# A change to a kernel

A Trainium2 kernel in Tile. Each change is traced through the code before it is run; then its result is given, and at the end why.

## The inputs

From the reference program:

~~~python
kernel_name = 'mk_cond_resid_d2_seqx_1024_8a9c8b'
def setup_inputs(seed: int = 0):
    np.random.seed(seed)
    _w = jnp.asarray
    def _rec_inputs():
        import jax
        import jax.numpy as jnp
        _rk = jax.random.key(seed)
        x = -0.000125 + 0.9999 * jax.random.normal(jax.random.fold_in(_rk, 1), (64, 256, 1024), jnp.float32)
        _lenS = 256 - jax.random.randint(jax.random.fold_in(_rk, 7), (64,), 0, max(1, 256 // 4) + 1, jnp.int32)
        _lenS2 = 256 - jax.random.randint(jax.random.fold_in(_rk, 8), (64,), 0, max(1, 256 // 4) + 1, jnp.int32)
        cond_1024 = (-0.00493535 + 1.00056 * jax.random.normal(jax.random.fold_in(_rk, 11), (64, 1024), jnp.float32))
        return x, cond_1024
    x, cond_1024 = _rec_inputs()
    def _L0_cond_setup():
        import jax, jax.numpy as jnp
        import numpy as np
        N, T, D, H = (64, 512, 1024, 1024)
        key = jax.random.key(seed)
        k1, k2, k3, k4 = jax.random.split(key, 4)
        x = jax.random.normal(k1, (N, T, D), dtype=jnp.float32)
        h0 = jax.random.normal(k2, (N, H), dtype=jnp.float32)
        Wx = jax.random.normal(k3, (D, H), dtype=jnp.float32) / np.sqrt(D)
        Wh = jax.random.normal(k4, (H, H), dtype=jnp.float32) / np.sqrt(H)
        b = jnp.zeros((H,), dtype=jnp.float32)
        return {'x': x, 'h0': h0, 'Wx': Wx, 'Wh': Wh, 'b': b}
    _L0_cond_all = _L0_cond_setup()
    _L0_cond_in = {k: v for k, v in _L0_cond_all.items() if k in ('Wx', 'Wh', 'b', )}
    del _L0_cond_all
    def _L1_cond_setup():
        import jax, jax.numpy as jnp
        import numpy as np
        INV_SQRT2 = 0.7071067811865476
        key = jax.random.key(seed)
        k1, k2, k3, k4 = jax.random.split(key, 4)
        B, N, d = (8, 4096, 1024)
        scale = 1.0 / np.sqrt(d)
        return {'v': jax.random.normal(k1, (B, N, d), dtype=jnp.float32), 'q_pool': jax.random.normal(k2, (B, d), dtype=jnp.float32), 'W1': jax.random.normal(k3, (d, d), dtype=jnp.float32) * scale, 'b1': jnp.zeros((d,), dtype=jnp.float32), 'W2': jax.random.normal(k4, (d, d), dtype=jnp.float32) * scale, 'b2': jnp.zeros((d,), dtype=jnp.float32)}
    _L1_cond_all = _L1_cond_setup()
    _L1_cond_in = {k: v for k, v in _L1_cond_all.items() if k in ('W1', 'b1', 'W2', 'b2', )}
    del _L1_cond_all
    return {
        "x": x,
        "cond_1024": cond_1024,
        "L0_cond_Wx": _L0_cond_in["Wx"],
        "L0_cond_Wh": _L0_cond_in["Wh"],
        "L0_cond_b": _L0_cond_in["b"],
        "L1_cond_W1": _L1_cond_in["W1"],
        "L1_cond_b1": _L1_cond_in["b1"],
        "L1_cond_W2": _L1_cond_in["W2"],
        "L1_cond_b2": _L1_cond_in["b2"],
    }
~~~

## The kernel

This version passes the check below.

~~~python
from contextlib import ExitStack
import numpy as np
import concourse.bacc as bacc
import concourse.bass as bass
import concourse.tile as tile
from concourse import mybir
from concourse._compat import with_exitstack
from concourse.bass_utils import run_bass_kernel_spmd
F32 = mybir.dt.float32
F32R = mybir.dt.float32r
I32 = mybir.dt.int32
BF16 = mybir.dt.bfloat16
AF = mybir.ActivationFunctionType
ALU = mybir.AluOpType
N, T, D = 64, 256, 1024
P = 128
R = 32
Q = P // R
B = D // P
G = N // R
F = D // Q
W = G * F
E = F // 2
KB = B // 2
S = 2
M = 3
NP = T // S
HALF = 512
HIGH = -(1 << 12)
UP = float(1 << 12)
DOWN = 1.0 / UP
WARM = 6
LATE = 3
AHEAD = 2
ALONE = LATE + B + 1
RINGS = 1024
@with_exitstack
def tile_cond_resid(
    ctx: ExitStack,
    tc: tile.TileContext,
    xT: bass.AP,
    xN: bass.AP,
    condT: bass.AP,
    wx: bass.AP,
    wh: bass.AP,
    w1T: bass.AP,
    w2T: bass.AP,
    b: bass.AP,
    b1: bass.AP,
    b2: bass.AP,
    yT: bass.AP,
):
    nc = tc.nc
    const = ctx.enter_context(tc.tile_pool(name="const", bufs=1))
    wpool = ctx.enter_context(tc.tile_pool(name="weights", bufs=B))
    slabs = ctx.enter_context(tc.tile_pool(name="slabs", bufs=AHEAD + 4))
    split = ctx.enter_context(tc.tile_pool(name="split", bufs=1))
    xwpool = ctx.enter_context(tc.tile_pool(name="xw", bufs=3))
    work = ctx.enter_context(tc.tile_pool(name="work", bufs=2))
    sums = ctx.enter_context(tc.tile_pool(name="sums", bufs=1))
    dram = ctx.enter_context(tc.tile_pool(name="dram", bufs=2, space=bass.MemoryType.DRAM))
    one_pool = ctx.enter_context(tc.tile_pool(name="acc1", bufs=1, space=bass.MemoryType.PSUM))
    pairs = {}
    def slab(name: str):
        return slabs.tile([P, D], F32, tag="slab", name=name)
    def load_x(i: int):
        pairs[i] = slab(f"x{i}")
        return nc.sync.dma_start(out=pairs[i], in_=xT[i])
    def high_bits(v, name: str):
        t = split.tile([P, D], I32, tag="high", name=name)
        nc.vector.tensor_scalar(out=t, in0=v.bitcast(I32), scalar1=HIGH, scalar2=None, op0=ALU.bitwise_and)
        return t[:].bitcast(F32)
    def sums_tile(name: str):
        return wpool.tile([P, D], F32, tag="t", bufs=3 * KB // 2, name=name)
    def load_weight(k: int):
        raw = sums_tile(f"wx{k}") if k < 3 * KB // 2 else slab(f"wx{k}")
        (nc.sync if k else nc.scalar).dma_start(out=raw, in_=wx[k])
        return raw
    def split_weight(raw, k: int) -> list:
        w0 = high_bits(raw[:], f"wx_high{k}")
        three = [wpool.tile([P, D], F32R, tag=f"wx{i}", name=f"wx{i}_{k}") for i in range(3)]
        nc.scalar.copy(three[0], w0)
        nc.vector.tensor_sub(three[1], raw, w0)
        w1 = three[1][:].bitcast(F32)
        nc.vector.scalar_tensor_tensor(out=three[2], in0=w1, scalar=-UP, in1=w0, op0=ALU.mult, op1=ALU.add)
        nc.scalar.activation(three[1], w1, AF.Copy, scale=UP)
        return three
    def load_bias(v: bass.AP, pool, tag: str, name: str):
        t = pool.tile([P, G, F], F32, tag=tag, name=name)
        for q in range(Q):
            for g in range(G):
                nc.sync.dma_start(out=t[q * R : (q + 1) * R, g, :], in_=v[q : q + 1, :].broadcast_to((R, F)))
        return t[:].rearrange("p g f -> p (g f)")
    def halves(w):
        v = w[:].rearrange("p (q c e) -> p c q e", q=Q, c=2)
        return v[:, 0], v[:, 1]
    class StrassenWeight:
        def __init__(self, raw: list):
            b11, b12, b21, b22 = ([halves(v)[c] for v in raw[r * KB : (r + 1) * KB]] for r in range(2) for c in range(2))
            self.b12 = b12
            self.sides = {1: b11, 2: b21, 3: b22, 7: b12}
        def new(self, i: int, a: list, b: list) -> None:
            out = self.sides[i] = []
            for k in range(KB):
                if k % 2 == 0:
                    two = sums_tile(f"t{i}_{k}")[:].rearrange("p (k q e) -> p k q e", k=2, q=Q)
                out.append(two[:, k % 2])
                nc.vector.tensor_sub(out[k], a[k], b[k])
        def first(self) -> None:
            self.new(5, self.b12, self.sides[1])
        def second(self) -> None:
            self.new(6, self.sides[3], self.sides[5])
        def third(self) -> None:
            b = self.sides
            for k in range(KB):
                nc.vector.tensor_sub(self.b12[k], b[3][k], self.b12[k])
        def fourth(self) -> None:
            self.new(4, self.sides[2], self.sides[6])
    def strassen_product(out, a, i: int, first: bool = False) -> None:
        for k in range(KB):
            for q in range(Q):
                nc.tensor.matmul(
                    out=out[q * R : (q + 1) * R],
                    lhsT=a[:, k * R : (k + 1) * R],
                    rhs=wh_s.sides[i][k][:, q],
                    start=first and k == 0,
                    stop=k == KB - 1,
                    skip_group_check=True,
                    tile_position=(0, q * R),
                )
    def plain_product(ps, vT, w, k: int, of=None, start: bool = True, stop: bool = True) -> None:
        for g in range(G):
            col = of(g) if of else (g * B + k) * R
            for q in range(Q):
                nc.tensor.matmul(
                    out=ps[q * R : (q + 1) * R, g * F : (g + 1) * F],
                    lhsT=vT[:, col : col + R],
                    rhs=w[:, q * F : (q + 1) * F],
                    start=start and k == 0 and g == 0,
                    stop=stop and k == B - 1,
                    skip_group_check=True,
                    tile_position=(0, q * R),
                )
    def strassen_sides(hT, t: int):
        a11, a12, a21, a22 = (hT[:, i * E : (i + 1) * E] for i in range(4))
        s = sums.tile([P, 4, E], F32, tag="s", name=f"s{t}")
        nc.vector.tensor_add(s[:, 0], a21, a22)
        nc.vector.tensor_sub(s[:, 2], a11, a21)
        nc.vector.tensor_sub(s[:, 1], s[:, 0], a11)
        nc.vector.tensor_sub(s[:, 3], a12, s[:, 1])
        return {1: a11, 2: a12, 3: s[:, 3], 4: a22, 5: s[:, 0], 6: s[:, 1], 7: s[:, 2]}
    def flat(v):
        return v[:].rearrange("p i e -> p (i e)")
    def put(xw, t: int):
        acc = bank("acc", f"acc{t}")
        nc.scalar.copy(acc, flat(xw))
        return acc
    def h_product(acc, a: dict, t: int):
        m16, m57 = (bank(f"m{i}", f"m{i}_{t}") for i in (16, 57))
        m16, m5, m7 = m16[:, :E], m57[:, :E], m57[:, E : 2 * E]
        part = [acc[:, i * E : (i + 1) * E] for i in range(3)]
        y = sums.tile([P, 4, E], F32, tag="y", name=f"y{t}")
        u = sums.tile([P, E], F32, tag="u", name=f"u{t}")
        strassen_product(m16, a[1], 1, True)
        nc.scalar.copy(y[:, 0], m16)
        strassen_product(part[0], a[2], 2) if t != S else None
        strassen_product(m5, a[5], 5, True)
        strassen_product(m16, a[6], 6)
        nc.scalar.copy(u, m16)
        strassen_product(m7, a[7], 7)
        strassen_product(part[0], a[2], 2) if t == S else None
        if t == 1:
            for k in range(B - 2, B):
                gate_block(k)
        nc.vector.tensor_add(
            y[:, 1:3], m57[:, : 2 * E].rearrange("p (i e) -> p i e", i=2), u[:].unsqueeze(1).broadcast_to((P, 2, E))
        )
        nc.vector.tensor_add(y[:, 3], m7, y[:, 1])
        strassen_product(part[2], a[4], 4)
        strassen_product(part[1], a[3], 3)
        h = work.tile([P, W], F32, tag="h", bufs=1, name=f"h{t}")
        nc.vector.tensor_add(h, acc, flat(y))
        return h
    def bank(tag: str, name: str):
        return one_pool.tile([P, HALF], F32, tag=tag, name=name)
    def x_matmul(acc, v, which: int, h: int, k: int, start=False, stop=False) -> None:
        nc.tensor.matmul(
            out=acc[h],
            lhsT=v[:, k * P : (k + 1) * P],
            rhs=wx_s[k][which][:, h * HALF : (h + 1) * HALF],
            start=start and k == 0,
            stop=stop and k == B - 1,
        )
    class XWork:
        def __init__(self, i: int):
            self.i, x = i, pairs[i]
            self.high = high_bits(x[:], f"x_high{i}")
        def split(self) -> None:
            self.low()
            self.difference()
        def low(self) -> None:
            i, x = self.i, pairs[self.i]
            self.x1 = split.tile([P, D], F32R, tag="x1", name=f"x1_{i}")
            nc.vector.tensor_sub(self.x1, x, self.high)
        def difference(self) -> None:
            i = self.i
            self.x2 = split.tile([P, D], F32R, tag="x2", name=f"x2_{i}")
            nc.vector.scalar_tensor_tensor(
                out=self.x2, in0=self.high, scalar=1.0 + DOWN, in1=pairs[i], op0=ALU.mult, op1=ALU.subtract
            )
        def cast(self) -> None:
            self.x0 = split.tile([P, D], F32R, tag="x0", name=f"x0_{self.i}")
            nc.scalar.copy(self.x0, self.high)
        def begin(self) -> None:
            self.mixed = [bank(f"mixed{h}", f"mixed{h}_{self.i}") for h in range(2)]
            self.main = [bank(f"main{h}", f"main{h}_{self.i}") for h in range(2)]
        def take_mixed(self) -> None:
            self.sum = split.tile([P, D], F32, tag="sum", name=f"sum_{self.i}")
            for h in range(2):
                s = self.sum[:, h * HALF : (h + 1) * HALF]
                nc.scalar.activation(s, self.mixed[h], AF.Copy, scale=-1.0)
                nc.gpsimd.tensor_add(s, s, b_row[:, h * HALF : (h + 1) * HALF])
        def block(self, k: int) -> None:
            for h in range(2):
                x_matmul(self.main, self.x0, 0, h, k, start=True)
            for h in range(2):
                x_matmul(self.mixed, self.x2, 2, h, k, True, True)
            for h in range(2):
                x_matmul(self.main, self.x1, 1, h, k, stop=True)
        def whole(self) -> None:
            self.begin()
            for h in range(2):
                for k in range(B):
                    x_matmul(self.mixed, self.x2, 2, h, k, True, True)
            for h in range(2):
                for k in range(B):
                    x_matmul(self.main, self.x1, 1, h, k, start=True)
            for h in range(2):
                for k in range(B):
                    x_matmul(self.main, self.x0, 0, h, k, stop=True)
        def first(self) -> None:
            self.cast()
            self.begin()
            def low() -> None:
                for k in range(B):
                    x_matmul(self.main, self.x1, 1, 0, k, start=True)
            low() if self.i == 2 else None
            for h in range(2):
                for k in range(B):
                    x_matmul(self.mixed, self.x2, 2, h, k, True, True)
            self.take_mixed()
            low() if self.i > 2 else None
        def second(self) -> None:
            for k in range(B):
                x_matmul(self.main, self.x1, 1, 1, k, start=True)
            for h in range(2):
                for k in range(B):
                    x_matmul(self.main, self.x0, 0, h, k, stop=True)
        def finish(self) -> list:
            for h in range(2):
                self.finish_half(h)
            return self.relay()
        def finish_half(self, h: int) -> None:
            v = self.sum[:, h * HALF : (h + 1) * HALF]
            nc.vector.scalar_tensor_tensor(
                out=v, in0=self.main[h], scalar=1.0 + DOWN, in1=v, op0=ALU.mult, op1=ALU.add
            )
        def relay(self) -> list:
            return self.reload(self.store()[0])
        def store(self):
            d = dram.tile([P, D], F32, tag="sum_d", name=f"sum_d{self.i}")
            return d, nc.sync.dma_start(out=d, in_=self.sum)
        def reload(self, d, late: bool = False) -> list:
            d = d[:].rearrange("(s g m) (q f) -> s q m g f", s=S, g=G, q=Q)
            xw = []
            for s in range(S):
                name = f"xw{self.i * S + s}"
                if late and (self.i * S + s) % 4 == 3:
                    t = const.tile([P, 4, E], F32, tag="h0T", name=name)
                else:
                    t = xwpool.tile([P, 4, E], F32, tag="xw", name=name)
                for q in range(Q):
                    nc.sync.dma_start(
                        out=t[q * R : (q + 1) * R].rearrange("m (g c) e -> m g (c e)", g=G), in_=d[s, q]
                    )
                xw.append(t)
            return xw
    h0T = const.tile([P, W], F32, tag="h0T", name="h0T")
    b_row = const.tile([P, D], F32, tag="b_row", name="b_row")
    wx_raw = [load_weight(0)]
    pairs[0] = slab("x0")
    for part in (slice(0, 2 * P), slice(2 * P, D)):
        nc.sync.dma_start(out=pairs[0][:, part], in_=xT[0][:, part])
        if part.start == 0:
            wx_raw.append(load_weight(1))
    load_x(1)
    wx_raw += [load_weight(k) for k in range(2, B)]
    nc.sync.dma_start(out=h0T, in_=condT)
    wx_s, wh_raw = [], []
    for k in range(B):
        wh_raw.append(wpool.tile([P, D], F32, tag="wh", name=f"wh_{k}"))
        nc.sync.dma_start(out=wh_raw[k], in_=wh[k])
    b_n = load_bias(b.rearrange("o (q f) -> (o q) f", q=Q), xwpool, "xw", "b_n")
    nc.sync.dma_start(out=b_row, in_=b.broadcast_to((P, D)))
    load_x(2)
    ctx.enter_context(tc.manual_schedule(engines={mybir.EngineType.PE}))
    in_order = ExitStack()
    in_order.enter_context(tc.manual_schedule(engines={mybir.EngineType.DVE, mybir.EngineType.Activation}))
    idle = const.tile([P, W], BF16, tag="spare", name="idle")
    nc.vector.memset(idle, 0.0)
    for _ in range(WARM):
        nc.tensor.matmul(out=bank("m16", "unused"), lhsT=idle[:, :P], rhs=idle, start=True, stop=True)
    acc, acc1, gate_ps = bank("acc", "acc0"), bank("m57", "acc1_raw"), bank("gate", "gate_ps1")
    def x_block(k: int) -> None:
        for s, ps in enumerate((acc, acc1)):
            plain_product(ps, pairs[0], wx_raw[k], k, lambda g: (k * S + s) * N + g * R, stop=s == 1)
    def h_block(k: int) -> None:
        plain_product(acc, h0T, wh_raw[k], k, start=False)
    w1 = []
    def load_w1(k: int) -> None:
        w1.append(sums_tile(f"w1_{k}") if k < 3 * KB // 2 else slab(f"w1_{k}"))
        nc.sync.dma_start(out=w1[k], in_=w1T[k])
    def split_block(k: int) -> None:
        wx_s.append(split_weight(wx_raw[k], k))
    def gate_block(k: int) -> None:
        plain_product(gate_ps, h0T, w1[k], k)
    for k in range(B):
        x_block(k)
        split_block(k)
        if k == 0:
            now = XWork(1)
            now.split()
            now.cast()
            now.begin()
        if k in (3, 5):
            now.block(k // 4)
    for k in range(B):
        load_w1(k)
    for k in range(B):
        h_block(k)
    b1_n = load_bias(b1, const, "spare", "b1_n")
    def gate_hidden(z):
        tc.keep_in_program_order(nc.vector.tensor_add(z, gate_ps, z))
        s = work.tile([P, W], F32, tag="h", bufs=1, name="s1")
        nc.scalar.activation(s, z, AF.Sigmoid)
        nc.vector.tensor_mul(s, s, z)
        g1T = const.tile([P, W], F32, tag="factor", name="g1T")
        nc.vector.transpose(g1T, s)
        return g1T
    def gate_factor(z):
        nc.vector.tensor_add(z, gate_ps, z)
        nc.scalar.activation(z, z, AF.Sigmoid)
        factor = const.tile([P, W], F32, tag="factor", name="factor")
        nc.vector.transpose(factor, z)
        nc.vector.tensor_scalar_add(factor, factor, 2.0)
        return factor
    def blocks(v):
        return v[:].rearrange("p (g b m) -> p g b m", g=G, b=B)
    def x_step(t: int):
        x = pairs[t // S][:].rearrange("p (b s g m) -> p s g b m", b=B, s=S, g=G)
        return x[:, t % S]
    def of_step(x, s: int):
        return x[:].rearrange("p (b s g m) -> p s g b m", b=B, s=S, g=G)[:, s]
    def scale(x, s: int) -> None:
        nc.gpsimd.tensor_mul(of_step(x, s), of_step(x, s), blocks(factor))
    h = work.tile([P, W], F32, tag="h", bufs=1, name="h0")
    nc.vector.tensor_add(h, acc, b_n)
    kept, again, factor = [], [], None
    for t in range(ALONE):
        i, s = divmod(t, S)
        if s == 0 and t:
            xw = xw_next
        if t:
            h = h_product(acc, sides, t)
        hT = work.tile([P, W], F32, tag="hT", name=f"hT{t}")
        nc.scalar.activation(h, h, AF.Tanh)
        nc.vector.transpose(hT, h)
        sides = strassen_sides(hT, t)
        if t == 0:
            acc = bank("acc", "acc1")
            nc.vector.tensor_add(acc, acc1, b_n)
            for k in range(2, B):
                if k == B - 1:
                    for j in range(4):
                        gate_block(j)
                now.block(k)
            now.take_mixed()
            for k in range(4, B - 2):
                gate_block(k)
            later = XWork(2)
            wh_s = StrassenWeight(wh_raw)
            wh_s.first()
            wh_s.second()
            wh_s.third()
            wh_s.fourth()
            xw_next = now.finish()
            later.split()
        elif s == 0:
            acc = put(xw[1], t + 1)
            now.second()
            later = XWork(i + 2)
            later.split()
            xw_next = now.finish()
        if s == 1 and t + 1 < ALONE:
            now = later
            now.first()
            acc = put(xw_next[0], t + 1)
        if t == 1:
            in_order.close()
        if t == 2:
            g1T = gate_hidden(b1_n)
            b2_n = load_bias(b2, const, "h0T", "b2_n")
        x = pairs[i]
        if t == 0:
            hT0 = hT
        elif t == 1:
            for r, v in enumerate((hT0, hT)):
                tc.keep_in_program_order(nc.gpsimd.tensor_add(of_step(x, r), of_step(x, r), blocks(v)))
        elif t + 1 < ALONE:
            nc.gpsimd.tensor_add(of_step(x, s), of_step(x, s), blocks(hT))
        if LATE <= t < LATE + B:
            k = t - LATE
            if k == 0:
                gate_ps = bank("gate", "gate_ps2")
            w2 = slab(f"w2_{k}")
            nc.sync.dma_start(out=w2, in_=w2T[k])
            plain_product(gate_ps, g1T, w2, k)
            if k == B - 1:
                factor = gate_factor(b2_n)
        if t + 1 == ALONE:
            break
        if factor is not None:
            scale(x, s)
        elif s == S - 1:
            kept.append(dram.tile([P, D], F32, tag="kept", bufs=(LATE + B) // S, name=f"kept{i}"))
            nc.sync.dma_start(out=kept[i], in_=x)
        if s == S - 1:
            del pairs[i]
        if s == S - 1 or t + 2 == ALONE:
            load_x(i + 3)
    ctx.enter_context(
        tc.manual_schedule(
            engines={
                mybir.EngineType.DVE,
                mybir.EngineType.Activation,
                mybir.EngineType.Pool,
                mybir.EngineType.SP,
            }
        )
    )
    xws = {ALONE // S: xw_next}
    def quad(v, j: int):
        return v[:, j * E : (j + 1) * E]
    def put_part(t: int, j: int):
        part = bank(("acc", "m57", "gate")[j], f"acc{t}_{j}")[:, :E]
        nc.scalar.copy(part, xws[t // S][t % S][:, j])
        return part
    def residual(t: int, hT) -> None:
        v = x_step(t)
        nc.vector.tensor_add(v, v, blocks(hT))
    def not_ahead_of(dma, ins) -> None:
        tc.add_manual_dep(
            dma.ins,
            ins.ins.name,
            mybir.DependencyInfo(mybir.DependencyClass.Sync, mybir.DependencyReason.DATA),
            reason="transfers stay out of the products of h",
        )
    def store_y(i: int) -> None:
        nc.sync.dma_start(out=yT[i], in_=pairs.pop(i))
    groups = [M] * ((T - ALONE) // M - 1) + [(T - ALONE) % M + M]
    done = [ALONE // S - 1]
    loaded = [i + 3]
    def load_next() -> None:
        k = loaded[0] + 1
        if k > done[0] + 5:
            return
        if k < NP:
            load_x(k)
        elif k == NP:
            ends.append(slab("ends"))
            nc.sync.dma_start(out=ends[0][:, :W], in_=xN)
        loaded[0] = k
    def store_done(t: int) -> None:
        while (done[0] + 1) * S <= t + 1:
            store_y(done[0])
            done[0] += 1
    def beside_x(t: int, later, coming, scaled: list, end: int, mark):
        if later:
            d, dma = later.store()
            not_ahead_of(dma, mark)
        fresh = loaded[0] < NP
        load_next()
        if later:
            xws[later.i] = later.reload(d, True)
        now, half = coming, len(scaled) // 2
        many = now.i + 1 < NP and now.i <= end // S
        now.whole()
        residual(t, hT)
        for r in scaled[: half + 1]:
            scale(pairs[r // S], r % S)
        if many:
            store_done(scaled[half])
            load_next()
        now.take_mixed()
        if mark:
            accs[:] = [put_part(t + 1, j) for j in range(3)]
        def prepare():
            if now.i + 1 == NP:
                return None
            nxt = XWork(now.i + 1)
            nxt.difference()
            nxt.low()
            return nxt
        nxt = prepare()
        if not fresh and not factors:
            x_n, factor_n = ends[0][:, :W], ends[0][:, W:]
            nc.vector.transpose(factor_n, factor)
            nc.vector.tensor_mul(x_n, x_n, factor_n)
            factors.append(factor_n)
        now.finish_half(0)
        now.finish_half(1)
        for r in scaled[half + 1 :]:
            scale(pairs[r // S], r % S)
        kept_step()
        if now.i <= end // S:
            d, _ = now.store()
            store_done(t)
            xws[now.i] = now.reload(d, True)
            if many:
                now = nxt
                now.cast()
                now.whole()
                now.take_mixed()
                nxt = prepare()
                now.finish_half(0)
                now.finish_half(1)
                return now, nxt
            return None, nxt
        store_done(t)
        return now, nxt
    again = []
    def kept_step() -> None:
        n, odd = divmod(gaps[0], 2)
        gaps[0] += 1
        def at(v, n: int):
            return v[n // S].rearrange("p (b s n) -> p s b n", b=B, s=S)[:, n % S]
        if n > S * len(kept):
            return
        if odd and again:
            v = again[0][:].rearrange("p (b g m) -> p g b m", b=B, g=G)
            nc.gpsimd.tensor_mul(v, v, blocks(factor))
        if not odd:
            if again:
                v = again.pop()[:].rearrange("p (b n) -> p b n", b=B)
                nc.sync.dma_start(out=at(yT, n - 1), in_=v)
            if n < S * len(kept):
                again.append(const.tile([P, W], F32, tag="spare", name=f"again{n}"))
                v = again[0][:].rearrange("p (b n) -> p b n", b=B)
                nc.sync.dma_start(out=v, in_=at(kept, n))
    accs = [put_part(ALONE, j) for j in range(3)]
    ends, factors, gaps = [], [], [0]
    later.cast()
    later, coming = beside_x(t, None, later, [t], t + groups[0], None)
    first = ALONE
    for t in range(ALONE, T):
        i, s = divmod(t, S)
        final = t == T - 1
        last_of_group = t == first + groups[0] - 1
        xw = xws[i][s]
        m16, m5, m7 = (bank(tag, f"{tag}_h{t}")[:, :E] for tag in ("m16", "main0", "main1"))
        y = sums.tile([P, 4, E], F32, tag="y", name=f"y{t}")
        u = sums.tile([P, E], F32, tag="u", name=f"u{t}")
        h = work.tile([P, W], F32, tag="h", bufs=1, name=f"h{t}")
        hT = None if final else work.tile([P, W], F32, tag="hT", name=f"hT{t}")
        nxt = [None] * 3
        def tanh(j: int) -> None:
            nc.scalar.activation(quad(h, j), quad(h, j), AF.Tanh)
        def transpose(j: int) -> None:
            if not final:
                nc.vector.transpose(quad(hT, j), quad(h, j))
        def put_next(j: int) -> None:
            if not last_of_group:
                nxt[j] = put_part(t + 1, j)
        def times_factor(v: slice) -> None:
            nc.vector.tensor_mul(h[:, v], h[:, v], ends[0][:, W + v.start : W + v.stop])
        def plus_x(v: slice) -> None:
            nc.vector.tensor_add(h[:, v], h[:, v], ends[0][:, v])
            nc.sync.dma_start(out=yT[i][:, W + v.start : W + v.stop], in_=h[:, v])
        strassen_product(m16, sides[1], 1, True)
        nc.scalar.copy(y[:, 0], m16)
        if t == first and coming is not None:
            coming.cast()
        strassen_product(accs[2], sides[4], 4)
        strassen_product(accs[0], sides[2], 2)
        strassen_product(m5, sides[5], 5, True)
        nc.vector.tensor_add(quad(h, 0), accs[0], y[:, 0])
        tanh(0)
        nc.vector.tensor_add(y[:, 3], m5, xw[:, 3])
        transpose(0)
        if final:
            times_factor(slice(0, E))
            plus_x(slice(0, E))
        elif t > T - 4:
            v = x_step(t - 1)
            nc.vector.tensor_mul(v, v, blocks(factor))
            store_y(i - 1) if t == T - S else None
        put_next(0)
        strassen_product(m16, sides[6], 6)
        mark = nc.scalar.copy(u, m16)
        nc.vector.tensor_add(y[:, 3], y[:, 3], u)
        nc.vector.tensor_add(y[:, 2], accs[2], u)
        put_next(2)
        strassen_product(m7, sides[7], 7, True)
        for o in (3, 2):
            nc.vector.tensor_add(quad(h, o), m7, y[:, o])
        tanh(3)
        tanh(2)
        nc.vector.tensor_add(y[:, 1], m5, u)
        transpose(3)
        strassen_product(accs[1], sides[3], 3)
        nc.vector.tensor_add(quad(h, 1), accs[1], y[:, 1])
        tanh(1)
        if final:
            times_factor(slice(F, W))
            times_factor(slice(E, F))
            plus_x(slice(E, F))
            plus_x(slice(F, W))
            break
        transpose(2)
        put_next(1)
        transpose(1)
        sides = strassen_sides(hT, t)
        accs = nxt
        if t == T - 2:
            last = slab("last")
            residual(t, hT)
            nc.vector.tensor_mul(blocks(last[:, :W]), x_step(t), blocks(factor))
            nc.sync.dma_start(out=yT[i][:, :W], in_=last[:, :W])
        elif last_of_group:
            group = range(first, t + 1)
            first = t + 1
            del groups[0]
            later, coming = beside_x(t, later, coming, list(group), t + groups[0], mark)
        else:
            residual(t, hT)
def kernel(x, cond_1024, L0_cond_Wx, L0_cond_Wh, L0_cond_b, L1_cond_W1, L1_cond_b1, L1_cond_W2, L1_cond_b2):
    def laid(a):
        return np.ascontiguousarray(np.asarray(a))
    def rows(w):
        return laid(np.asarray(w).reshape(Q, B, R, D).transpose(1, 0, 2, 3)).reshape(B, P, D)
    ins = {
        "xT": laid(np.asarray(x).reshape(N, NP, S, Q, B, R).transpose(1, 3, 5, 4, 2, 0)).reshape(NP, P, B * S * N),
        "xN": laid(np.asarray(x)[:, -1].reshape(G, R, Q, F).transpose(2, 1, 0, 3)).reshape(P, W),
        "condT": laid(np.asarray(cond_1024).reshape(G, R, Q, B, R).transpose(2, 4, 0, 3, 1)).reshape(P, W),
        "wx": rows(L0_cond_Wx),
        "wh": rows(L0_cond_Wh),
        "w1T": rows(np.asarray(L1_cond_W1).T),
        "w2T": rows(np.asarray(L1_cond_W2).T),
        "b": laid(L0_cond_b).reshape(1, D),
        "b1": laid(L1_cond_b1).reshape(Q, F),
        "b2": laid(L1_cond_b2).reshape(Q, F),
    }
    nc = bacc.Bacc("TRN2", target_bir_lowering=False, num_devices=1, dynamic_dma_scratch_size=RINGS)
    args = [nc.dram_tensor(name, a.shape, F32, kind="ExternalInput").ap() for name, a in ins.items()]
    args.append(nc.dram_tensor("yT", (NP, P, B * S * N), F32, kind="ExternalOutput").ap())
    with tile.TileContext(nc) as tc:
        tile_cond_resid(tc, *args)
    r = run_bass_kernel_spmd(nc, [ins], core_ids=[0])
    yT = r.results[0]["yT"]
    y = np.empty((G, R, NP, S, Q, B, R), np.float32)
    y[:, :, :-1] = yT[:-1].reshape(NP - 1, Q, R, B, S, G, R).transpose(5, 6, 0, 4, 1, 3, 2)
    y[:, :, -1] = yT[-1].reshape(Q, R, S, G, B, R).transpose(3, 5, 2, 0, 4, 1)
    y = y.reshape(N, T, D)
    y[:, -1] = yT[-1].reshape(Q, R, S, G, F)[:, :, 1].transpose(2, 1, 0, 3).reshape(N, D)
    return y
~~~

## The check

Each version is built for the chip and then run in the instruction-level simulator with its race detector on. The run must end, and the outputs must be finite and agree with the reference within bounds. A version can fail by a data race, a semaphore race, a deadlock, NaN or inf, wrong values, a read of memory that it has not written, or a refusal by the build. The simulator fills memory that was never written with NaN and refuses most reads of bytes that still belong to an earlier tile. Tile gives a tile its slot at its first write; tiles of one tag take their slots in the order in which the code first writes them, while other ready work may be reordered; a deadlock over slots is found when the kernel is built.

## Change 1, to the kernel above

~~~diff
--- before.py
+++ after.py
@@ -26,6 +26,7 @@
 M = 3
 NP = T // S
 HALF = 512
+HP = P // 2
 HIGH = -(1 << 12)
 UP = float(1 << 12)
 DOWN = 1.0 / UP
@@ -229,15 +230,23 @@
                 x_matmul(self.main, self.x1, 1, h, k, stop=True)
         def whole(self) -> None:
             self.begin()
-            for h in range(2):
-                for k in range(B):
-                    x_matmul(self.mixed, self.x2, 2, h, k, True, True)
-            for h in range(2):
-                for k in range(B):
-                    x_matmul(self.main, self.x1, 1, h, k, start=True)
-            for h in range(2):
-                for k in range(B):
-                    x_matmul(self.main, self.x0, 0, h, k, stop=True)
+            for turned in range(2):
+                for acc, v, which in ((self.mixed, self.x2, 2), (self.main, self.x1, 1), (self.main, self.x0, 0)):
+                    for k in range(B):
+                        for r in range(2):
+                            h = r ^ turned
+                            rows = slice(r * HP, (r + 1) * HP)
+                            nc.tensor.matmul(
+                                out=acc[h],
+                                lhsT=v[rows, k * P : (k + 1) * P],
+                                rhs=wx_s[k][which][rows, h * HALF : (h + 1) * HALF],
+                                start=not turned and k == 0 and which > 0,
+                                stop=turned == 1 and k == B - 1 and which != 1,
+                                skip_group_check=True,
+                                tile_position=(r * HP, 0),
+                            )
+                    if not turned and which != 1:
+                        nc.scalar.copy(turn, acc[1][:1, :1])
         def first(self) -> None:
             self.cast()
             self.begin()
@@ -557,6 +566,7 @@
                 again.append(const.tile([P, W], F32, tag="spare", name=f"again{n}"))
                 v = again[0][:].rearrange("p (b n) -> p b n", b=B)
                 nc.sync.dma_start(out=v, in_=at(kept, n))
+    turn = const.tile([1, 1], F32, tag="turn", name="turn")
     accs = [put_part(ALONE, j) for j in range(3)]
     ends, factors, gaps = [], [], [0]
     later.cast()
~~~

### Trace

1. The diff by hunk.
- Hunk 1: `HP = P // 2` = 64.
- Hunk 2: `XWork.whole` is rewritten. Each K=128 matmul becomes two K=64 matmuls on row tiles 0 and 64, spread over passes `turned` = 0, 1. It touches banks `mixed0/1` and `main0/1`, operands `x0/x1/x2` and `wx_s[k][which]`, and the start/stop flags. It adds ScalarE copies from `acc[1][:1, :1]` into `turn`.
- Hunk 3: a new tile `turn`, [1, 1] F32, pool `const`, its own tag, declared before the first `beside_x`.

2. Names and space. `turn` is assigned in the outer function before `beside_x(t, None, later, ...)`, the first caller of `whole`, so the closure resolves it. It is only written, by ScalarE, and never read. The loop variable `acc` is local to `whole` and leaves the outer `acc` alone. SBUF grows by one padded small tile; no sum is needed. The PSUM tags stay m16, acc, m57, gate, mixed0, mixed1, main0, main1: 8 banks as before.

3. Coverage, with `h = r ^ turned`.
- turned 0: r=0 gives h=0, r=1 gives h=1.
- turned 1: r=0 gives h=1, r=1 gives h=0.

Each bank h receives rows 0:64 in one pass and rows 64:128 in the other, for k = 0..7 and all three products. For k=7, `lhsT` is `v[64:128, 896:1024]`, shape [64, 128], and `rhs` is [64, 512]. The output is [128, 512] fp32, one bank. Every term of the old contraction appears exactly once.

4. Operand legality. Both operands start at partition `r * HP`, and `tile_position=(r * HP, 0)` matches, as the Trainium skill's "TensorE: Matmul & The Clock Gate" requires: row from the operands' start, column from the output's start, at 0/32/64/96. Whether float32r is allowed with a 64-row tile, the Trainium skill does not say. The ScalarE copy reads PSUM partition 0 in fp32 and writes SBUF, which is legal for that engine.

5. Start flags: `start=not turned and k == 0 and which > 0`.
- mixed, which=2: turned 0, k=0 is True for r=0 (mixed0) and r=1 (mixed1). Each output covers 128 partitions, so the bits of the whole bank clear.
- main, which=1: the same for main0 and main1.
- main, which=0: False throughout, so it accumulates onto the x1 sums.
- turned 1: all False.

Does any bank get a second start, or none? Each gets exactly one, on its first matmul in program order, so no stale sum survives and no partial sum is overwritten.

6. Stop flags. `turned == 1 and k == B - 1 and which != 1` marks the last matmul of mixed0/1 (which=2, k=7) and of main0/1 (which=0, k=7). These are the last writes in each bank. `skip_group_check=True` is set on every matmul of `whole`.

7. Mid-group reads. After the turned-0 mixed products, ScalarE reads `mixed[1][0, 0]`; after the turned-0 x0 products it reads `main[1][0, 0]`. Both elements were written by the starting matmul, so neither read is of unwritten bytes. The Trainium skill's "PSUM — Partial Sum Buffer" allows a synchronised read of a partial sum, and Tile orders any same-bank pair of two engines, so PE write, copy, PE write are chained with semaphores. A builder check on reading before `stop` is not among the printed lines.

8. Row tiles sharing a bank. The same page warns that two row tiles writing one bank × quadrant at once collide, and Tile gives two TensorE instructions queue order only. PE is under `manual_schedule`, so the order is the program order. The sequence, as (row tile → bank):
- A: turned 0 mixed: 0→mixed0, 64→mixed1, eight times; the last is 64→mixed1. Then copy 1.
- B: turned 0 x1: 0→main0, 64→main1.
- C: turned 0 x0: the same mapping; the last is 64→main1. Then copy 2.
- D: turned 1 mixed: 0→mixed1, 64→mixed0.
- E, F: turned 1 main: 0→main1, 64→main0.

Within each pass a bank has a single row tile. The hazard lies at the turn.

9. The turn, bank by bank.
- mixed1: last write from tile 64 ends A. Copy 1 waits on it. The first matmul of D writes mixed1 from tile 0 and waits on copy 1 as a write after read. Ordered.
- mixed0: last write from tile 0 is second to last in A; first write from tile 64 is second in D. Matmuls start and complete in program order on TensorE, so copy 1's wait on the last matmul of A also covers the one before it. The second matmul of D starts no earlier than the first, which waited on copy 1. Ordered through the chain.
- main1: last write from tile 64 ends C, copy 2 waits on it, and the first matmul of E waits on copy 2. Ordered.
- main0: last write from tile 0 is second to last in C; first write from tile 64 is second in E, behind the wait on copy 2. Ordered by the same argument as mixed0.

The choice of `acc[1]` makes this hold: it is both the last bank written before the turn and the first written after it.

10. Earlier users of the banks. `main0/main1` also serve as `m5/m7`, written by K=128 `strassen_product` matmuls and read by VectorE. The new tile takes its slot only after those readers finish, and they waited on the matmuls. After `whole`, `take_mixed` and `finish_half` read all four banks before the next tile of each tag is written. That holds for the back-to-back `now.whole()` under `many` too, where `finish_half(0/1)` precede it.

11. Deadlock on ScalarE, which is in manual order here. Copies 1 and 2 wait on turned-0 matmuls, which need `x0/x1/x2` and free banks. `coming.cast()` or `later.cast()` precedes `whole` in program order, as does `now.cast()` under `many`. D and E wait on the copies. The ScalarE instructions ahead of the copies (`tanh(1)`, the earlier `take_mixed` and `put_part`) depend on work earlier in program order. All waits point backwards, so no cycle forms. `take_mixed` now waits until D ends, later than before, and everything behind it on ScalarE follows `whole` in program order.

12. Numerics. The same products are summed in fp32 in another order, with K split into halves; the difference is rounding-sized.

13. Weighing. Coverage, flags, reads and waits all close. The riskiest new access is the tile-64 write into `main[0]` in E against the tile-0 write in C, closed by `nc.scalar.copy(turn, acc[1][:1, :1])` together with in-order matmul completion. The remaining risks, in order: a detector that does not credit this transitive order and reports a bank conflict; a refusal of float32r on a row tile or of the mid-group read. The printed lines show neither. The forecast is a pass.

Verdict before the run: it passes the check (chance of passing: 66 in 100).

### Result

The version passed the check. It also gave the right result on a Trainium2 chip.

## Why change 1 passed

A near version failed with a data race:

~~~text
PsumBankConflict: PSUM bank conflict (core 0): PE WRITE(mixed1_7_2620) and the earlier PE WRITE(mixed1_7_2620) both use PSUM bank 5, partitions 0-31, and nothing orders them: the earlier instruction is PE instruction #1868 and engine PE is only synchronized with PE instructions through #1852. PSUM collision: two Tensor Engine matmuls from different row tiles (stationary operands at SBUF partitions 64 and 0, tiling mode 64x128) write the same PSUM bank quadrant (partitions 0-127 and 0-127) without ordering. The PE array runs different row tiles of one tiling mode concurrently; on trn2 this is NRT error 1004 (PSUM_COLLISION) at 4 or more fp32 columns per matmul and silently wrong sums at 1-2 c [cut]
~~~

From that version to this one:

~~~diff
--- before.py
+++ after.py
@@ -185,11 +185,4 @@
     def bank(tag: str, name: str):
         return one_pool.tile([P, HALF], F32, tag=tag, name=name)
-    def in_turn(later, sooner) -> None:
-        tc.add_manual_dep(
-            later.ins,
-            sooner.ins.name,
-            mybir.DependencyInfo(mybir.DependencyClass.Sync, mybir.DependencyReason.DATA),
-            reason="two row tiles write one bank in turn",
-        )
     def x_matmul(acc, v, which: int, h: int, k: int, start=False, stop=False) -> None:
         nc.tensor.matmul(
@@ -238,5 +231,4 @@
         def whole(self) -> None:
             self.begin()
-            ended = {}
             for turned in range(2):
                 for acc, v, which in ((self.mixed, self.x2, 2), (self.main, self.x1, 1), (self.main, self.x0, 0)):
@@ -245,5 +237,5 @@
                             h = r ^ turned
                             rows = slice(r * HP, (r + 1) * HP)
-                            ins = nc.tensor.matmul(
+                            nc.tensor.matmul(
                                 out=acc[h],
                                 lhsT=v[rows, k * P : (k + 1) * P],
@@ -254,7 +246,6 @@
                                 tile_position=(r * HP, 0),
                             )
-                            if turned and k == 0 and r == 0 and which > 0:
-                                in_turn(ins, ended[which // 2])
-                    ended[which // 2] = ins
+                    if not turned and which != 1:
+                        nc.scalar.copy(turn, acc[1][:1, :1])
         def first(self) -> None:
             self.cast()
@@ -576,4 +567,5 @@
                 v = again[0][:].rearrange("p (b n) -> p b n", b=B)
                 nc.sync.dma_start(out=v, in_=at(kept, n))
+    turn = const.tile([1, 1], F32, tag="turn", name="turn")
     accs = [put_part(ALONE, j) for j in range(3)]
     ends, factors, gaps = [], [], [0]
~~~

The weakest place is the turn in `whole`, where each bank passes to the other row tile: `mixed[1]` is written from tile 64 in `turned` 0 and from tile 0 in `turned` 1. The Trainium skill's "PSUM — Partial Sum Buffer" states the deciding rule: different row tiles must not use one bank at the same time, and software has to order them.

`nc.scalar.copy(turn, acc[1][:1, :1])` keeps it right. ScalarE waits for the last tile-64 write to `acc[1]`, and the first tile-0 write after the turn waits for ScalarE. Matmuls complete in program order on TensorE, so `acc[0]` is covered too.

The near version had `in_turn(ins, ended[which // 2])` instead, a manual dependency between two TensorE matmuls. Its message names two PE writes to `mixed1_7_2620`, bank 5, from operands at partitions 64 and 0. The earlier write is #1868, and PE is synchronized only through #1852, 16 earlier, the length of one product pass (8 × 2). The pair is likely the last mixed matmul of `turned` 0 and the first of `turned` 1, the pair `in_turn` joined; that edge left no wait the checker credited. Message and page agree: error 1004 from 4 fp32 columns, and these matmuls write 512. No chip run of the near version is shown.

The trace in hindsight. Step 9 decided it: it followed the chain write, copy, write for `mixed1` and `main1`, and in-order completion for `mixed0` and `main0`.

Steps 4 and 7 left their doubts open rather than guessing. The pass settles all three doubts of step 13: the build accepted float32r on a 64-row tile, the read before `stop` was not refused, and the detector raised no conflict on `acc[0]`, which neither copy into `turn` reads. The right result on the chip supports this separately; whether the order on `acc[0]` holds on every chip run rests on the skill's in-order rule.

To carry over. When a change splits K over row tiles that accumulate into one PSUM bank, list (row tile → bank) in program order and find a real completion wait at each hand-over. Here a read of the bank by another engine supplied it, and a manual dependency between the two matmuls did not satisfy the check.
